# Placement of semaphore waits in the cross-attention batch loop on the GpSimd and Vector engines

A Trainium2 kernel in raw Bass, reviewed for correctness before it was run.

## The reference

~~~python
import numpy as np
import jax
import jax.numpy as jnp
def _softmax(x, axis=-1):
    return jax.nn.softmax(x, axis=axis)
def _gelu(x):
    return jax.nn.gelu(x, approximate=True)
def _silu(x):
    return jax.nn.silu(x)
def _sigmoid(x):
    return jax.nn.sigmoid(x)
def _layernorm(x, axis=-1, eps=1e-05):
    m = jnp.mean(x, axis=axis, keepdims=True)
    v = jnp.var(x, axis=axis, keepdims=True)
    return (x - m) / jnp.sqrt(v + eps)
def _scatter_add(tgt, idx, src, axis=0):
    return tgt.at[idx].add(src)
def _segment_sum(src, seg, n):
    return jax.ops.segment_sum(src, seg, n)
kernel_name = 'mk_perceiver_d1_seqx_r8_f74ceb'
def setup_inputs(seed: int=0):
    np.random.seed(seed)
    _w = jnp.asarray
    def _rec_inputs():
        import jax
        import jax.numpy as jnp
        _rk = jax.random.key(seed)
        x = 7.22e-05 + 1 * jax.random.normal(jax.random.fold_in(_rk, 1), (128, 32, 128), jnp.float32)
        _lenS = 32 - jax.random.randint(jax.random.fold_in(_rk, 7), (128,), 0, max(1, 32 // 4) + 1, jnp.int32)
        _lenS2 = 257 - jax.random.randint(jax.random.fold_in(_rk, 8), (128,), 0, max(1, 257 // 4) + 1, jnp.int32)
        _ctx_1024P = jax.random.normal(jax.random.fold_in(_rk, 11), (128, 16, 128), jnp.float32)
        _ctx_1024c = jax.random.dirichlet(jax.random.fold_in(_rk, 511), 0.3 * jnp.ones((16,), jnp.float32), (128, 257))
        _ctx_1024t = jnp.einsum('bsk,bkd->bsd', _ctx_1024c, _ctx_1024P)
        _ctx_1024t = _ctx_1024t * jax.lax.rsqrt(jnp.mean(jnp.square(_ctx_1024t)) + 1e-12) * 0.953939
        ctx_1024 = 4.13588e-05 + 0.999923 * (_ctx_1024t + 0.3 * jax.random.normal(jax.random.fold_in(_rk, 611), (128, 257, 128), jnp.float32))
        _validS = jnp.arange(32)[None, :] < _lenS[:, None]
        _validS2 = jnp.arange(257)[None, :] < _lenS2[:, None]
        _causal = jnp.tril(jnp.ones((32, 32), dtype=bool))
        mask_BxSxS2_ik1 = jnp.where(jnp.broadcast_to(_validS2[:, None, :], (128, 32, 257)), 1, 0).astype(jnp.int32)
        return (x, ctx_1024, mask_BxSxS2_ik1)
    x, ctx_1024, mask_BxSxS2_ik1 = _rec_inputs()
    def _L0_xattn_setup():
        import jax, jax.numpy as jnp
        import numpy as np
        HID = 128
        HEADS = 16
        HEAD_DIM = HID // HEADS
        def _split_heads(x, W, b):
            B, S, _ = x.shape
            y = x @ W + b
            return y.reshape(B, S, HEADS, HEAD_DIM).transpose(0, 2, 1, 3)
        key = jax.random.key(seed)
        ks = jax.random.split(key, 12)
        B, S = (4, 256)
        inp = {'query': jax.random.normal(ks[0], (B, S, HID), dtype=jnp.float32), 'key': jax.random.normal(ks[1], (B, S, HID), dtype=jnp.float32), 'value': jax.random.normal(ks[2], (B, S, HID), dtype=jnp.float32), 'mask': jax.random.randint(ks[3], (B, S, S), 0, 2, dtype=jnp.int32), 'Wq': jax.random.normal(ks[4], (HID, HID), dtype=jnp.float32) * (1.0 / np.sqrt(HID)), 'bq': jnp.zeros((HID,), dtype=jnp.float32), 'Wk': jax.random.normal(ks[5], (HID, HID), dtype=jnp.float32) * (1.0 / np.sqrt(HID)), 'bk': jnp.zeros((HID,), dtype=jnp.float32), 'Wv': jax.random.normal(ks[6], (HID, HID), dtype=jnp.float32) * (1.0 / np.sqrt(HID)), 'bv': jnp.zeros((HID,), dtype=jnp.float32), 'Wo': jax.random.normal(ks[7], (HID, HID), dtype=jnp.float32) * (1.0 / np.sqrt(HID)), 'bo': jnp.zeros((HID,), dtype=jnp.float32)}
        return inp
    _L0_xattn_all = _L0_xattn_setup()
    _L0_xattn_in = {k: v for k, v in _L0_xattn_all.items() if k in ('Wq', 'bq', 'Wk', 'bk', 'Wv', 'bv', 'Wo', 'bo')}
    del _L0_xattn_all
    def _L0_attn_setup():
        import jax, jax.numpy as jnp
        import numpy as np
        D_MODEL = 128
        N_HEAD = 16
        N_KV_HEAD = 4
        HEAD_DIM = D_MODEL // N_HEAD
        N_GROUP = N_HEAD // N_KV_HEAD
        ROPE_BASE = 10000.0
        ROPE_DIM = HEAD_DIM
        def _rope_tables(seq_len, dtype):
            half = ROPE_DIM // 2
            inv_freq = 1.0 / ROPE_BASE ** (jnp.arange(0, half, dtype=jnp.float32) * 2.0 / ROPE_DIM)
            pos = jnp.arange(seq_len, dtype=jnp.float32)
            freqs = pos[:, None] * inv_freq[None, :]
            return (jnp.cos(freqs).astype(dtype), jnp.sin(freqs).astype(dtype))
        def _apply_rope(t):
            S = t.shape[2]
            cos, sin = _rope_tables(S, t.dtype)
            half = ROPE_DIM // 2
            t1 = t[..., :half]
            t2 = t[..., half:ROPE_DIM]
            rot = jnp.concatenate([t1 * cos - t2 * sin, t1 * sin + t2 * cos], axis=-1)
            if ROPE_DIM < t.shape[-1]:
                rot = jnp.concatenate([rot, t[..., ROPE_DIM:]], axis=-1)
            return rot
        key = jax.random.key(seed)
        ks = jax.random.split(key, 5)
        B, S = (1, 512)
        sd = 1.0 / np.sqrt(D_MODEL)
        x = jax.random.normal(ks[0], (B, S, D_MODEL), dtype=jnp.float32)
        w_q = jax.random.normal(ks[1], (D_MODEL, N_HEAD * HEAD_DIM), dtype=jnp.float32) * sd
        w_k = jax.random.normal(ks[2], (D_MODEL, N_KV_HEAD * HEAD_DIM), dtype=jnp.float32) * sd
        w_v = jax.random.normal(ks[3], (D_MODEL, N_KV_HEAD * HEAD_DIM), dtype=jnp.float32) * sd
        w_o = jax.random.normal(ks[4], (D_MODEL, D_MODEL), dtype=jnp.float32) * sd
        return {'x': x, 'w_q': w_q, 'w_k': w_k, 'w_v': w_v, 'w_o': w_o}
    _L0_attn_all = _L0_attn_setup()
    _L0_attn_in = {k: v for k, v in _L0_attn_all.items() if k in ('w_q', 'w_k', 'w_v', 'w_o')}
    del _L0_attn_all
    def _L0_ffn_setup():
        import jax, jax.numpy as jnp
        import numpy as np
        key = jax.random.key(seed)
        k0, k1, k2, k3 = jax.random.split(key, 4)
        B, S, D, F, E = (8, 256, 128, 256, 8)
        x = jax.random.normal(k0, (B, S, D), dtype=jnp.float32)
        Wg = jax.random.normal(k1, (D, E), dtype=jnp.float32) * 0.02
        W1 = jax.random.normal(k2, (E, D, F), dtype=jnp.float32) * 0.02
        W2 = jax.random.normal(k3, (E, F, D), dtype=jnp.float32) * 0.02
        return {'x': x, 'Wg': Wg, 'W1': W1, 'W2': W2}
    _L0_ffn_all = _L0_ffn_setup()
    _L0_ffn_in = {k: v for k, v in _L0_ffn_all.items() if k in ('Wg', 'W1', 'W2')}
    del _L0_ffn_all
    return {'x': x, 'ctx_1024': ctx_1024, 'mask_BxSxS2_ik1': mask_BxSxS2_ik1, 'L0_xattn_Wq': _L0_xattn_in['Wq'], 'L0_xattn_bq': _L0_xattn_in['bq'], 'L0_xattn_Wk': _L0_xattn_in['Wk'], 'L0_xattn_bk': _L0_xattn_in['bk'], 'L0_xattn_Wv': _L0_xattn_in['Wv'], 'L0_xattn_bv': _L0_xattn_in['bv'], 'L0_xattn_Wo': _L0_xattn_in['Wo'], 'L0_xattn_bo': _L0_xattn_in['bo'], 'L0_attn_w_q': _L0_attn_in['w_q'], 'L0_attn_w_k': _L0_attn_in['w_k'], 'L0_attn_w_v': _L0_attn_in['w_v'], 'L0_attn_w_o': _L0_attn_in['w_o'], 'L0_ffn_Wg': _L0_ffn_in['Wg'], 'L0_ffn_W1': _L0_ffn_in['W1'], 'L0_ffn_W2': _L0_ffn_in['W2']}
def reference(x, ctx_1024, mask_BxSxS2_ik1, L0_xattn_Wq, L0_xattn_bq, L0_xattn_Wk, L0_xattn_bk, L0_xattn_Wv, L0_xattn_bv, L0_xattn_Wo, L0_xattn_bo, L0_attn_w_q, L0_attn_w_k, L0_attn_w_v, L0_attn_w_o, L0_ffn_Wg, L0_ffn_W1, L0_ffn_W2):
    import jax
    import jax.numpy as jnp
    def _L0_xattn_ref(query, key, value, mask, Wq, bq, Wk, bk, Wv, bv, Wo, bo):
        import jax, jax.numpy as jnp
        import numpy as np
        HID = 128
        HEADS = 16
        HEAD_DIM = HID // HEADS
        def _split_heads(x, W, b):
            B, S, _ = x.shape
            y = x @ W + b
            return y.reshape(B, S, HEADS, HEAD_DIM).transpose(0, 2, 1, 3)
        B, S, _ = query.shape
        Q = _split_heads(query, Wq, bq)
        K = _split_heads(key, Wk, bk)
        V = _split_heads(value, Wv, bv)
        scale = 1.0 / jnp.sqrt(jnp.asarray(HEAD_DIM, dtype=Q.dtype))
        energy = jnp.einsum('bhqd,bhkd->bhqk', Q, K) * scale
        m = mask[:, None, :, :]
        energy = jnp.where(m == 0, jnp.asarray(-1000000000.0, dtype=energy.dtype), energy)
        attn = jax.nn.softmax(energy, axis=-1)
        out = jnp.einsum('bhqk,bhkd->bhqd', attn, V)
        out = out.transpose(0, 2, 1, 3).reshape(B, S, HID)
        return out @ Wo + bo
    def _L0_attn_ref(x, w_q, w_k, w_v, w_o):
        import jax, jax.numpy as jnp
        import numpy as np
        D_MODEL = 128
        N_HEAD = 16
        N_KV_HEAD = 4
        HEAD_DIM = D_MODEL // N_HEAD
        N_GROUP = N_HEAD // N_KV_HEAD
        ROPE_BASE = 10000.0
        ROPE_DIM = HEAD_DIM
        def _rope_tables(seq_len, dtype):
            half = ROPE_DIM // 2
            inv_freq = 1.0 / ROPE_BASE ** (jnp.arange(0, half, dtype=jnp.float32) * 2.0 / ROPE_DIM)
            pos = jnp.arange(seq_len, dtype=jnp.float32)
            freqs = pos[:, None] * inv_freq[None, :]
            return (jnp.cos(freqs).astype(dtype), jnp.sin(freqs).astype(dtype))
        def _apply_rope(t):
            S = t.shape[2]
            cos, sin = _rope_tables(S, t.dtype)
            half = ROPE_DIM // 2
            t1 = t[..., :half]
            t2 = t[..., half:ROPE_DIM]
            rot = jnp.concatenate([t1 * cos - t2 * sin, t1 * sin + t2 * cos], axis=-1)
            if ROPE_DIM < t.shape[-1]:
                rot = jnp.concatenate([rot, t[..., ROPE_DIM:]], axis=-1)
            return rot
        B, S, _ = x.shape
        q = (x @ w_q).reshape(B, S, N_HEAD, HEAD_DIM).transpose(0, 2, 1, 3)
        k = (x @ w_k).reshape(B, S, N_KV_HEAD, HEAD_DIM).transpose(0, 2, 1, 3)
        v = (x @ w_v).reshape(B, S, N_KV_HEAD, HEAD_DIM).transpose(0, 2, 1, 3)
        q = _apply_rope(q)
        k = _apply_rope(k)
        k = jnp.repeat(k, N_GROUP, axis=1)
        v = jnp.repeat(v, N_GROUP, axis=1)
        scale = 1.0 / jnp.sqrt(jnp.asarray(HEAD_DIM, dtype=x.dtype))
        scores = jnp.einsum('bhqd,bhkd->bhqk', q, k) * scale
        attn = jax.nn.softmax(scores, axis=-1)
        out = jnp.einsum('bhqk,bhkd->bhqd', attn, v)
        out = out.transpose(0, 2, 1, 3).reshape(B, S, D_MODEL)
        return out @ w_o
    def _L0_ffn_ref(x, Wg, W1, W2):
        import jax, jax.numpy as jnp
        import numpy as np
        B, S, D = x.shape
        E = Wg.shape[1]
        T = B * S
        cap = max(1, T // E)
        xt = x.reshape(T, D)
        logits = xt @ Wg
        probs = jax.nn.softmax(logits, axis=-1)
        pT = probs.T
        _, top_idx = jax.lax.top_k(pT, cap)
        sel = jnp.zeros((E, T), dtype=bool).at[jnp.arange(E)[:, None], top_idx].set(True)
        masked = jnp.where(sel, pT, -jnp.inf)
        assigned = sel.any(axis=0)
        tok2exp = jnp.where(assigned, jnp.argmax(masked, axis=0), jnp.argmax(pT, axis=0))
        weights = jnp.take_along_axis(probs, tok2exp[:, None], axis=1)[:, 0]
        out = jnp.zeros_like(xt)
        for e in range(E):
            gate = jnp.where(tok2exp == e, weights, 0.0)
            h = jax.nn.gelu(xt @ W1[e], approximate=False) @ W2[e]
            out = out + gate[:, None] * h
        return out.reshape(B, S, D)
    x = x + _L0_xattn_ref(_layernorm(x, axis=-1), ctx_1024, ctx_1024, mask_BxSxS2_ik1, L0_xattn_Wq, L0_xattn_bq, L0_xattn_Wk, L0_xattn_bk, L0_xattn_Wv, L0_xattn_bv, L0_xattn_Wo, L0_xattn_bo)
    x = x + _L0_attn_ref(_layernorm(x, axis=-1), L0_attn_w_q, L0_attn_w_k, L0_attn_w_v, L0_attn_w_o)
    x = x + _L0_ffn_ref(_layernorm(x, axis=-1), L0_ffn_Wg, L0_ffn_W1, L0_ffn_W2)
    return x
_drawn_inputs = setup_inputs
def setup_inputs(seed=0):
    import zlib
    import numpy as np
    out = dict(_drawn_inputs(seed))
    spreads = {'L0_xattn_bq': (0.0, 0.307),
     'L0_xattn_bk': (0.0, 0.8),
     'L0_xattn_bv': (0.0, 0.1),
     'L0_xattn_bo': (0.0, 0.1)}
    factors = {'L0_ffn_Wg': 8.0, 'L0_ffn_W1': 8.0, 'L0_ffn_W2': 8.0}
    for name, (base, spread) in spreads.items():
        noise = np.random.default_rng([zlib.crc32(name.encode()), seed]).standard_normal(out[name].shape)
        drawn = base * np.exp(spread * noise) if base else spread * noise
        out[name] = jnp.asarray(drawn.astype(out[name].dtype))
    for name, factor in factors.items():
        out[name] = (out[name] * factor).astype(out[name].dtype)
    return out
~~~

## The kernel before

This version passed the check below.

Parts that the change does not touch are left out, as marked.

~~~python
from contextlib import ExitStack
import numpy as np
import concourse.bass as bass
from concourse import mybir
F32 = mybir.dt.float32
I32 = mybir.dt.int32
ALU = mybir.AluOpType
ACT = mybir.ActivationFunctionType
AX_X = mybir.AxisListType.X
P = 128
HD = 8
NG = 4
SQ = 32
BT = P // SQ
BIG = float(2.0 ** 100)
EPS = 1e-5
def shape_constants(B, S):
    c = np.arange(P)
    one = np.float32
    out = {}
    out["ident"] = np.eye(P, dtype=one)
    out["headmask"] = (((c % 32) // HD)[:, None] == np.arange(4)[None, :]).astype(one)
# ... lines 23 to 36 left out
_CONSTS = ["ident", "headmask", "ownhead", "groupmask", "quadmask", "rope", "same_expert", "earlier_tile", "rank"]
def perceiver_block(nc, x, ctx_in, mask, Wq, bq, Wk, bk, Wv, bv, Wo, bo,
                    w_q, w_k, w_v, w_o, Wg, W1, W2,
                    c_ident, c_head, c_own, c_group, c_quad, c_rope, c_same, c_earlier, c_rank, out):
    NB, S, D = x.shape
    S2 = ctx_in.shape[1]
    T = NB * S
    NT = T // P
    KC = (S2 - 1) // P
    E, F = Wg.shape[1], W1.shape[2]
    FC = F // P
    CAP = max(1, T // E)
    assert (D, S, NB % BT, S2 - KC * P, E) == (P, SQ, 0, 1, 8)
    SCALE = 1.0 / float(np.sqrt(np.float32(HD)))
    HALVES = NT // 16
    with ExitStack() as ctx:
        def sb(name, shape, dt=F32):
            return ctx.enter_context(nc.sbuf_tensor(name, shape, dt))
        def sem(name):
            return ctx.enter_context(nc.semaphore(name))
        psum = [ctx.enter_context(nc.psum_tensor(f"bank{i}", [P, 512], F32)) for i in range(8)]
        ident = sb("ident", [P, P])
        headmask = sb("headmask", [P, 4])
        ownhead = sb("ownhead", [P, 16])
        groupmask = sb("groupmask", [4, P])
        quadmask = sb("quadmask", [P, 4])
        rope = sb("rope", [P, 2, S])
        same = sb("same", [P, P])
        earlier = sb("earlier", [P, P])
        rank = sb("rank", [P, 8])
        wq_s = sb("wq_s", [P, P])
        wk_s = sb("wk_s", [P, P])
        wv_s = sb("wv_s", [P, P])
        wo_s = sb("wo_s", [P, P])
        bias = sb("bias", [P, 3])
        bo_s = sb("bo_s", [1, P])
        brow = sb("brow", [1, P])
        ones1 = sb("ones1", [1, P])
        sw_q = sb("sw_q", [P, P])
        sw_k = sb("sw_k", [P, NG * HD])
        sw_v = sb("sw_v", [P, NG * HD])
        sw_o = sb("sw_o", [P, P])
        wqk = sb("wqk", [P, 4, P])
        wg_s = sb("wg_s", [P, E])
        w1_s = sb("w1_s", [P, E, F])
        w2_s = sb("w2_s", [P, E, FC, P])
        X = sb("X", [P, NT, P])
        QT = sb("QT", [P, T])
        OT = sb("OT", [P, T])
        XTT = QT
        stats = sb("stats", [P, NT, 6])
        mv = sb("mv", [P, NT, 2])
        std = sb("std", [P, NT])
        rstd = sb("rstd", [P, NT])
        RSUM = sb("RSUM", [P, NT, BT, NG])
        RIN = sb("RIN", [P, 4, NT, NG])
        xn = sb("xn", [P, 4, P])
        xg = sb("xg", [P, 2, 512])
        CX = sb("CX", [P, BT, KC, P])
        CXE = sb("CXE", [1, BT, P])
        MK = sb("MK", [P, BT, S2], I32)
        MB = sb("MB", [P, 2, S2])
        CT = sb("CT", [P, 2, S2])
        KT = sb("KT", [P, 2, S2])
        VT = sb("VT", [P, BT, KC * P])
        VE = sb("VE", [4, BT, P])
        QB = sb("QB", [P, 2, NG * 4, SQ])
        SM = sb("SM", [P, NG, S2])
        MN = sb("MN", [P, NG])
        PR = sb("PR", [P, 2, NG, S2])
        PT = sb("PT", [P, 2, KC * P])
        PTE = sb("PTE", [4, 2, P])
        OM = sb("OM", [P, 2, 4, SQ])
        RIE = sb("RIE", [P, 2, P])
        OTN = sb("OTN", [P, 2, P])
        xt = sb("xt", [P, 4, P])
        TQ = sb("TQ", [P, 4, 4, P])
        QKR = sb("QKR", [P, 4, 2, P])
        KB = sb("KB", [P, 4, BT, NG, SQ])
        VB = sb("VB", [P, 4, BT, NG, HD])
        SX = sb("SX", [P, 4, 16, SQ])
        smx = sb("smx", [P, 4, 16])
        ssum = sb("ssum", [P, 4, 16])
        sinv = sb("sinv", [P, 4, 16])
        SP = sb("SP", [P, 4, BT, P])
        SO = sb("SO", [P, 4, P])
        PRB = sb("PRB", [P, NT, E])
        rmx = sb("rmx", [P, NT])
        PRT = sb("PRT", [P, HALVES, P])
        cmp_ = sb("cmp", [P, HALVES, P])
        cnt = sb("cnt", [P, 1])
        thr = sb("thr", [P, 1], I32)
        thr_try = sb("thr_try", [P, 1], I32)
        bit_ok = sb("bit_ok", [P, 1], I32)
        GT = sb("GT", [P, HALVES, P])
        EQ = sb("EQ", [P, HALVES, P])
        PFX = sb("PFX", [P, HALVES, P])
        tot = sb("tot", [P, 2])
        need = sb("need", [P, 2])
        SEL = sb("SEL", [P, NT, E])
        KEY = sb("KEY", [P, NT, E])
        RT = sb("RT", [P, NT, E])
        any_ = sb("any_", [P, NT])
        GATE = sb("GATE", [P, NT, E])
        HT = sb("HT", [P, 2, FC, 512])
        zero_row = sb("zero_row", [P, P])
        warm = sb("warm", [1, 1])
        ld_x = sem("ld_x")
        ld_w = sem("ld_w")
        ld_ffn = sem("ld_ffn")
        dve_c = sem("dve_c")
        n0_std = sem("n0_std")
        n0_rstd = sem("n0_rstd")
        n0_xn = sem("n0_xn")
        n0_tr = sem("n0_tr")
        n0_xt = sem("n0_xt")
        n0_q = sem("n0_q")
        n0_qt = sem("n0_qt")
        warm_ok = sem("warm_ok")
        NLX = 4
        ld_ctx = [sem(f"ld_ctx{b}") for b in range(BT)]
        ld_mask = [sem(f"ld_mask{b}") for b in range(BT)]
        pe_l = sem("pe_l")
        pe_k = sem("pe_k")
        pe_v = sem("pe_v")
        pe_s = sem("pe_s")
        pe_t = sem("pe_t")
        pe_a = sem("pe_a")
        ev_l = sem("ev_l")
        ev_k = sem("ev_k")
        ev_v = sem("ev_v")
        ev_t = sem("ev_t")
        ev_o = sem("ev_o")
        dve_om = sem("dve_om")
        dve_min = sem("dve_min")
        act_exp = sem("act_exp")
        pool_q = sem("pool_q")
        pool_m = sem("pool_m")
        pe_rs = sem("pe_rs")
        dve_rs = sem("dve_rs")
        pool_r = sem("pool_r")
        pe_r = sem("pe_r")
        dve_otn = sem("dve_otn")
        pe_x1 = sem("pe_x1")
        dve_x1 = sem("dve_x1")
        dve_st1 = sem("dve_st1")
        brow_pe = sem("brow_pe")
        brow_ok = sem("brow_ok")
        n1_std = sem("n1_std")
        n1_rstd = sem("n1_rstd")
        a_xn = sem("a_xn")
        a_tr = sem("a_tr")
        a_xt = sem("a_xt")
        a_pj = sem("a_pj")
        a_tq = sem("a_tq")
        a_qk = sem("a_qk")
        a_vb = sem("a_vb")
        a_kb = sem("a_kb")
        a_s = sem("a_s")
        a_mx = sem("a_mx")
        a_sx = sem("a_sx")
        a_ex = sem("a_ex")
        a_sum = sem("a_sum")
        a_inv = sem("a_inv")
        a_pn = sem("a_pn")
        a_pt = sem("a_pt")
        a_sp = sem("a_sp")
        a_o = sem("a_o")
        a_so = sem("a_so")
        a_wo = sem("a_wo")
        a_x2 = sem("a_x2")
        a_st = sem("a_st")
        wqk_ok = sem("wqk_ok")
        n2_std = sem("n2_std")
        n2_rstd = sem("n2_rstd")
        r_xn = sem("r_xn")
        r_tr = sem("r_tr")
        r_xt = sem("r_xt")
        r_xtt = sem("r_xtt")
        r_lg = sem("r_lg")
        r_cp = sem("r_cp")
        t_act = sem("t_act")
        t_exp = sem("t_exp")
        t_pe = sem("t_pe")
        t_dve = sem("t_dve")
        t_done = sem("t_done")
        f_h = sem("f_h")
        f_g = sem("f_g")
        f_y = sem("f_y")
        f_x = sem("f_x")
        st_out = sem("st_out")
        block = ctx.enter_context(nc.Block())
        x_tiles = x.rearrange("(i b) s d -> (b s) i d", b=BT)
        out_tiles = out.rearrange("(i b) s d -> (b s) i d", b=BT)
        bits = list(range(29, -1, -1))
        def mm(o, l, r, start=True, stop=True):
            return nc.tensor.matmul(o, l, r, start=start, stop=stop, skip_group_check=True)
        def tr(o, i, n=P):
# ... lines 235 to 238 left out
        NW = 16 * (len(small) + 6 + 3 + 1)
        @block.sync
        def _(sp):
            for j in range(NLX):
                n = NT // NLX
                sp.dma_start(X[:, j * n:(j + 1) * n, :], x_tiles[:, j * n:(j + 1) * n, :]).then_inc(ld_x, 16)
            def load_batch(i, b, first):
                if not first:
                    sp.wait_ge(pe_l, i * BT + (b - BT + 1))
                sp.dma_start(CX[:, b, :, :], ctx_in[bass.ds(i * BT + b, 1), 0:KC * P, :]
                             .rearrange("a (j p) c -> p (a j) c", p=P)).then_inc(ld_ctx[b], 16)
                sp.dma_start(CXE[0:1, b, :], ctx_in[bass.ds(i * BT + b, 1), KC * P, :]).then_inc(ld_ctx[b], 16)
                if not first:
                    sp.wait_ge(pool_m, i * BT + (b - BT + 1))
                for r in range(4):
                    sp.dma_start(MK[r * SQ:(r + 1) * SQ, b, :],
                                 mask[bass.ds(i * BT + b, 1), :, :].rearrange("a q k -> (a q) k"))\
                        .then_inc(ld_mask[b], 16)
            for b in range(BT):
                load_batch(0, b, True)
# ... lines 259 to 268 left out
        def _(act):
            for dst, src in small:
                act.dma_start(dst[:, :], src).then_inc(ld_w, 16)
            for j, bvec in enumerate((bq, bk, bv)):
                act.dma_start(bias[:, j:j + 1], bvec.rearrange("(c a) -> c a", a=1)).then_inc(ld_w, 16)
            act.dma_start(bo_s[:, :], bo.rearrange("(a c) -> a c", a=1)).then_inc(ld_w, 16)
            act.dma_start(rope[:, :, :], c_rope.rearrange("p (a s) -> p a s", a=2)).then_inc(ld_w, 16)
            for g in range(NG):
                act.dma_start(sw_o[g * 32:(g + 1) * 32, :],
                              w_o.rearrange("(k g d) c -> g k d c", k=NG, g=4)[g]).then_inc(ld_w, 16)
            act.dma_start(brow[:, :], bo.rearrange("(a c) -> a c", a=1)).then_inc(ld_w, 16)
            act.wait_ge(warm_ok, 1)
            act.wait_ge(n0_std, 1)
            nc.scalar.activation(std[:, :], std[:, :], ACT.Sqrt).then_inc(n0_rstd, 1)
            with act.Fori(0, NT // 8) as i:
                for h in range(2):
                    act.wait_ge(n0_tr, i * 2 + (h + 1))
                    nc.scalar.activation(xg[:, h, :], psum[h][:, :], ACT.Copy).then_inc(n0_xt, 1)
            def evac_ctx(n, b):
                act.wait_ge(pe_l, n + 1)
                nc.scalar.activation(CT[:, b % 2, :], psum[0][:, 0:S2], ACT.Copy).then_inc(ev_l, 1)
            def evac_k(n, b):
                act.wait_ge(pe_k, n + 1)
                nc.scalar.activation(KT[:, b % 2, :], psum[1][:, 0:S2], ACT.Identity,
                                     bias=bias[:, 1:2]).then_inc(ev_k, 1)
            def exp_group(n, i, b, g):
                act.wait_ge(dve_min, 4 * n + (g + 1))
                nc.scalar.activation(PR[:, b % 2, g, :], SM[:, g, :], ACT.Exp, bias=MN[:, g:g + 1], scale=-1.0,
                                     accum_out=RSUM[:, bass.ds(i, 1), b, g:g + 1].rearrange("p a g -> p (a g)"))\
                    .then_inc(act_exp, 1)
            def batch(i, b, more):
                n = i * BT + b
                exp_group(n, i, b, 0)
                if more:
                    evac_ctx(n + 1, b + 1)
                exp_group(n, i, b, 1)
                if more:
                    evac_k(n + 1, b + 1)
                exp_group(n, i, b, 2)
                exp_group(n, i, b, 3)
            nc.scalar.activation(warm[:, :], warm[:, :], ACT.Exp)
            evac_ctx(0, 0)
            evac_k(0, 0)
            with act.Fori(0, NT - 1) as i:
                for b in range(BT):
                    batch(i, b, True)
            for b in range(BT):
                batch(NT - 1, b, b < BT - 1)
            act.wait_ge(n1_std, 1)
            nc.scalar.activation(std[:, :], std[:, :], ACT.Sqrt).then_inc(n1_rstd, 1)
            nc.scalar.activation(warm[:, :], warm[:, :], ACT.Exp)
            with act.Fori(0, NT // 4) as i:
                for j in range(4):
                    act.wait_ge(a_tr, i * 4 + (j + 1))
                    nc.scalar.activation(xt[:, j, :], psum[j][:, 0:P], ACT.Copy).then_inc(a_xt, 1)
                for j in range(4):
                    act.wait_ge(a_sx, i * 4 + (j + 1))
                    nc.scalar.activation(SX[:, j, :, :], SX[:, j, :, :], ACT.Exp, scale=SCALE).then_inc(a_ex, 1)
                for j in range(4):
                    act.wait_ge(a_pt, i * 4 + (j + 1))
                    nc.scalar.activation(SP[:, j, :, :].rearrange("p b k -> p (b k)"), psum[4 + j][:, :],
                                         ACT.Copy).then_inc(a_sp, 1)
                for j in range(4):
                    act.wait_ge(a_o, i * 4 + (j + 1))
                    nc.scalar.activation(SO[:, j, :], psum[j][:, 0:P], ACT.Copy).then_inc(a_so, 1)
            act.wait_ge(n2_std, 1)
            nc.scalar.activation(std[:, :], std[:, :], ACT.Sqrt).then_inc(n2_rstd, 1)
            with act.Fori(0, NT // 8) as i:
                for h in range(2):
                    act.wait_ge(r_tr, i * 2 + (h + 1))
                    nc.scalar.activation(xg[:, h, :], psum[h][:, :], ACT.Copy).then_inc(r_xt, 1)
            act.wait_ge(t_act, 1)
            nc.scalar.activation(PRB[:, :, :], PRB[:, :, :], ACT.Exp).then_inc(t_exp, 1)
            nc.scalar.activation(warm[:, :], warm[:, :], ACT.Gelu)
            with act.Fori(0, NT // 4) as i:
                for e in range(E):
                    for j in range(FC):
                        act.wait_ge(f_h, i * (E * FC) + (e * FC + j + 1))
                        if j == 0 and e >= 2:
                            act.wait_ge(f_y, i * E + (e - 1))
                        nc.scalar.activation(HT[:, e % 2, j, :], psum[2 * (e % 2) + j][:, :], ACT.Gelu)\
                            .then_inc(f_g, 1)
        @block.gpsimd
        def _(pool):
            nc.gpsimd.memset(warm[:, :], 0.0).then_inc(warm_ok, 1)
            nc.gpsimd.memset(ones1[:, :], 1.0)
            nc.gpsimd.memset(zero_row[:, :], 0.0)
            pool.wait_ge(ld_w, NW)
            pool.wait_ge(n0_qt, NT // 4)
            def batch(i, b, first):
                n = i * BT + b
                if not first:
                    pool.wait_ge(pe_s, 4 * n - 4)
                nc.gpsimd.tensor_tensor(
                    QB[:, b % 2, :, :],
                    QT[:, bass.ds(n * SQ, SQ)].rearrange("p (a q) -> p a q", a=1).broadcast_to([P, 16, SQ]),
                    ownhead[:, :].rearrange("p (a h) -> p h a", a=1).broadcast_to([P, 16, SQ]),
                    ALU.mult).then_inc(pool_q, 1)
                pool.wait_ge(n0_qt, NT // 4)
                pool.wait_ge(ld_mask[b], 64 * i + 64)
                if not first:
                    pool.wait_ge(dve_min, 4 * n - 4)
                nc.gpsimd.tensor_scalar(MB[:, b % 2, :], MK[:, b, :], 0.0, BIG, ALU.is_equal, ALU.mult)\
                    .then_inc(pool_m, 1)
            for b in range(BT):
                batch(0, b, b < 2)
            with pool.Fori(1, NT) as i:
                for b in range(BT):
                    batch(i, b, False)
            pool.wait_ge(dve_rs, 1)
            with pool.Fori(0, NT // 2) as i:
                for h in range(2):
                    pool.wait_ge(pe_r, i * 2)
                    nc.gpsimd.tensor_copy(
                        RIE[:, h, :].rearrange("p (g k d) -> p g k d", g=NG, k=4),
                        RIN[:, :, bass.ds(i * 2 + h, 1), :].rearrange("p k a g -> p g k a")
                        .broadcast_to([P, NG, 4, HD])).then_inc(pool_r, 1)
            with pool.Fori(0, NT // 4) as i:
                for j in range(4):
                    pool.wait_ge(a_qk, i * 4 + (j + 1))
                    for b in range(BT):
                        ins = nc.gpsimd.tensor_tensor(
                            KB[:, j, b, :, :],
                            QKR[:, j, 1, b * SQ:(b + 1) * SQ].rearrange("p (a q) -> p a q", a=1)
                            .broadcast_to([P, NG, SQ]),
                            headmask[:, :].rearrange("p (a h) -> p h a", a=1).broadcast_to([P, NG, SQ]),
                            ALU.mult)
                    ins.then_inc(a_kb, 1)
                for j in range(4):
                    pool.wait_ge(a_inv, i * 4 + (j + 1))
                    nc.gpsimd.tensor_tensor(
                        SX[:, j, :, :], SX[:, j, :, :],
                        sinv[:, j, :].rearrange("p (n a) -> p n a", a=1).broadcast_to([P, 16, SQ]),
                        ALU.mult).then_inc(a_pn, 1)
            with pool.Fori(0, NT // 8) as i:
                for h in range(2):
                    pool.wait_ge(r_xt, i * 2 + (h + 1))
                    nc.gpsimd.tensor_copy(XTT[:, bass.ds((i * 2 + h) * 512, 512)], xg[:, h, :])\
                        .then_inc(r_xtt, 1)
        @block.tensor
        def _(pe):
            pe.wait_ge(ld_w, NW)
            def project_q(g, h, prev):
                pe.wait_ge(n0_xt, g + 1)
                if not prev:
                    pe.wait_ge(n0_qt, g - 1)
                mm(psum[2 + h][:, :], wq_s[:, :], xg[:, h, :]).then_inc(n0_q, 1)
            with pe.Fori(0, NT // 8) as i:
                for h in range(2):
                    for j in range(4):
                        pe.wait_ge(n0_xn, i * 8 + (h * 4 + j + 1))
                        if j == 0:
                            last = None
                        last = tr(psum[h][:, j * P:(j + 1) * P], xn[:, j, :])
                        if j == 3:
                            last.then_inc(n0_tr, 1)
                    pe.wait_ge(n0_xt, i * 2 + (h + 1))
                    pe.wait_ge(n0_qt, i * 2 + h)
                    mm(psum[2 + h][:, :], wq_s[:, :], xg[:, h, :]).then_inc(n0_q, 1)
            def ctx_transpose(n, i, b, first):
                pe.wait_ge(ld_ctx[b % BT], 32 * i + 32)
                if not first:
                    pe.wait_ge(ev_v, n)
                for j in range(KC):
                    tr(psum[0][:, j * P:(j + 1) * P], CX[:, b % BT, j, :])
                tr(psum[0][:, KC * P:S2], CXE[0:1, b % BT, :], 1).then_inc(pe_l, 1)
            def keys(n, b, first):
                pe.wait_ge(ev_l, n + 1)
                if not first:
                    pe.wait_ge(ev_k, n)
                mm(psum[1][:, 0:S2], wk_s[:, :], CT[:, b % 2, :]).then_inc(pe_k, 1)
            def values(n, b):
                pe.wait_ge(ev_l, n + 1)
                for j in range(KC):
                    mm(psum[0][:, j * P:(j + 1) * P], CT[:, b % 2, j * P:(j + 1) * P], wv_s[:, :])
                mm(psum[0][0:4, KC * P:KC * P + P], CT[:, b % 2, KC * P:S2].broadcast_to([P, 4]), wv_s[:, :])\
                    .then_inc(pe_v, 1)
            def energy(n, b, g, first):
                if g == 0:
                    pe.wait_ge(ev_k, n + 1)
                    pe.wait_ge(pool_q, n + 1)
                if not (first and g < 2):
                    pe.wait_ge(dve_min, 4 * n + (g - 1))
                mm(psum[2 + g % 2][:, 0:S2], QB[:, b % 2, 4 * g:4 * g + 4, :].rearrange("p h q -> p (h q)"),
                   KT[:, b % 2, :]).then_inc(pe_s, 1)
            def turn(m, b, g, first):
                if g == 0:
                    pe.wait_ge(act_exp, 4 * m + 4)
                if not (first and g < 2):
                    pe.wait_ge(ev_t, 4 * m + (g - 1))
                bank = psum[4 + g % 2]
                if g == 0:
# ... lines 461 to 463 left out
                last.then_inc(pe_t, 1)
            def attend_last_key(m, q, b, first):
                pe.wait_ge(ev_t, 4 * m + 1)
                pe.wait_ge(ev_v, m + 1)
                if b % 2 == 0 and not first:
                    pe.wait_ge(ev_o, q - 1)
                col = (b % 2) * P
# ... lines 471 to 479 left out
            def step(i, b, prev, more, first_tile, second_tile_start):
# ... lines 481 to 509 left out
                if prev:
                    attend(m, pb, 3)
            pe.wait_ge(n0_qt, NT // 4)
            ctx_transpose(0, 0, 0, True)
            keys(0, 0, True)
# ... lines 515 to 614 left out
            pe.wait_ge(t_dve, 2 + nb)
            mm(psum[2][:, 0:1], same[:, :], cnt[:, :]).then_inc(t_pe, 1)
            pe.wait_ge(t_dve, 3 + nb)
            for a in range(HALVES):
                for c in range(a + 1):
                    last = mm(psum[3][:, a:a + 1], earlier[:, :] if c == a else same[:, :], tot[:, c:c + 1],
                              start=(c == 0), stop=(c == a))
            last.then_inc(t_pe, 1)
            pe.wait_ge(t_dve, 4 + nb)
            for a in range(HALVES):
                last = tr(psum[0][:, a * P:(a + 1) * P], GT[:, a, :])
            last.then_inc(t_pe, 1)
            pe.wait_ge(ld_ffn, 32)
            pe.wait_ge(r_xtt, NT // 4)
            pe.wait_ge(t_done, 1)
            def hidden(i, e, wait):
                for j in range(FC):
                    if wait:
                        pe.wait_ge(f_g, i * (E * FC) + ((e - 2) * FC + j + 1))
                    mm(psum[2 * (e % 2) + j][:, :], w1_s[:, e, j * P:(j + 1) * P],
                       XTT[:, bass.ds(i * 512, 512)]).then_inc(f_h, 1)
            def expand(i, e, wait):
                pe.wait_ge(f_g, i * (E * FC) + (e * FC + FC))
                if wait:
                    pe.wait_ge(f_x, i * (4 * E) + (4 * (e - 2) + 4))
                for t in range(4):
                    for j in range(FC):
                        last = mm(psum[4 + e % 2][:, t * P:(t + 1) * P], HT[:, e % 2, j, t * P:(t + 1) * P],
                                  w2_s[:, e, j, :], start=(j == 0), stop=(j == FC - 1))
                last.then_inc(f_y, 1)
            with pe.Fori(0, NT // 4) as i:
                hidden(i, 0, False)
                for e in range(E):
                    if e + 1 < E:
                        hidden(i, e + 1, e + 1 >= 2)
                    expand(i, e, e >= 2)
                pe.wait_ge(f_x, i * (4 * E) + 4 * E)
        @block.vector
        def _(dve):
            V = nc.vector
            chain = [0]
            def link(ins):
                chain[0] += 1
                ins.then_inc(dve_c, 1)
                dve.wait_ge(dve_c, chain[0])
            def moments_to_rstd(st_sem, rs_sem):
                me, mo = stats[:, :, 1], stats[:, :, 4]
                link(V.tensor_tensor(mv[:, :, 0], me, mo, ALU.add))
                link(V.tensor_scalar(mv[:, :, 0], mv[:, :, 0], 0.5, None, ALU.mult))
                link(V.tensor_tensor(mv[:, :, 1], me, mv[:, :, 0], ALU.subtract))
                link(V.tensor_tensor(mv[:, :, 1], mv[:, :, 1], mv[:, :, 1], ALU.mult))
                link(V.tensor_tensor(std[:, :], stats[:, :, 2], stats[:, :, 5], ALU.add))
                link(V.tensor_scalar(std[:, :], std[:, :], 1.0 / D, EPS, ALU.mult, ALU.add))
                V.tensor_tensor(std[:, :], std[:, :], mv[:, :, 1], ALU.add).then_inc(st_sem, 1)
                dve.wait_ge(rs_sem, 1)
                link(V.reciprocal(rstd[:, :], std[:, :]))
            def normalise(dst, src, tile):
                return V.tensor_scalar(dst, src,
                                       mv[:, bass.ds(tile, 1), 0], rstd[:, bass.ds(tile, 1)],
                                       ALU.subtract, ALU.mult)
            link(V.memset(thr[:, :], 0))
            for q in range(NLX):
                dve.wait_ge(ld_x, 16 * NLX) if q == 0 else None
            with dve.Fori(0, NT) as i:
                V.bn_stats(stats[:, bass.ds(i, 1), :].rearrange("p a s -> p (a s)"),
                           X[:, bass.ds(i, 1), :].rearrange("p a c -> p (a c)")).then_inc(dve_st1, 1)
            dve.wait_ge(dve_st1, NT)
            moments_to_rstd(n0_std, n0_rstd)
            dve.wait_ge(ld_w, NW)
            qv = sw_q[:, :].rearrange("p (k g a f) -> p g k a f", k=NG, g=4, a=2)
            kv = sw_k[:, :].rearrange("p (k a f) -> p k a f", k=NG, a=2)
            for g in range(4):
                for a in range(2):
                    for w, s in ((0, a), (1, 1 - a)):
                        dst = wqk[:, w, g * 32:(g + 1) * 32].rearrange("p (k a f) -> p k a f", k=NG, a=2)
                        V.tensor_copy(dst[:, :, a, :], qv[:, g, :, s, :])
                        dst = wqk[:, 2 + w, g * 32:(g + 1) * 32].rearrange("p (k a f) -> p k a f", k=NG, a=2)
                        last = V.tensor_copy(dst[:, :, a, :], kv[:, :, s, :])
            last.then_inc(wqk_ok, 1)
            with dve.Fori(0, NT // 8) as i:
                for h in range(2):
                    dve.wait_ge(n0_tr, i * 2 + h)
                    for j in range(4):
                        t = i * 8 + (h * 4 + j)
                        normalise(xn[:, j, :], X[:, bass.ds(t, 1), :].rearrange("p a c -> p (a c)"), t)\
                            .then_inc(n0_xn, 1)
                    dve.wait_ge(n0_q, i * 2 + (h + 1))
                    V.tensor_scalar(QT[:, bass.ds((i * 2 + h) * 512, 512)], psum[2 + h][:, :],
                                    bias[:, 0:1], -SCALE, ALU.add, ALU.mult).then_inc(n0_qt, 1)
            def mask_min(n, b, g, first):
                dve.wait_ge(n0_qt, NT // 4)
                dve.wait_ge(pe_s, 4 * n + (g + 1))
                if g == 0:
                    dve.wait_ge(pool_m, n + 1)
                if not first:
                    dve.wait_ge(act_exp, 4 * n + (g - 3))
                V.tensor_tensor_reduce(SM[:, g, :], psum[2 + g % 2][:, 0:S2], MB[:, b % 2, :], 1.0, float(3e38),
                                       ALU.add, ALU.min, MN[:, g:g + 1]).then_inc(dve_min, 1)
            def evac_turned(m, b, g, first):
                dve.wait_ge(pe_t, 4 * m + (g + 1))
                if not (first and g < 2):
                    dve.wait_ge(pe_a, 4 * m + (g - 1))
                if g == 0:
                    V.tensor_copy(PTE[:, b % 2, :], psum[4][0:4, KC * P:KC * P + P])
                V.tensor_copy(PT[:, g % 2, :], psum[4 + g % 2][:, 0:KC * P]).then_inc(ev_t, 1)
            def evac_values(n, b):
                dve.wait_ge(pe_v, n + 1)
                V.tensor_copy(VT[:, b, :], psum[0][:, 0:KC * P])
                V.tensor_tensor(VE[:, b, :], psum[0][0:4, KC * P:KC * P + P], groupmask[:, :], ALU.mult)\
                    .then_inc(ev_v, 1)
            def evac_out(q, bank):
                dve.wait_ge(pe_a, 8 * q + 8)
                for s in range(2):
                    V.tensor_tensor(OM[:, s, :, :],
                                    psum[bank][:, s * P:(s + 1) * P].rearrange("p (h q) -> p h q", h=4),
                                    headmask[:, :].rearrange("p (a h) -> p h a", a=1).broadcast_to([P, 4, SQ]),
                                    ALU.mult).then_inc(dve_om, 1)
                dve.wait_ge(dve_om, 2 * q + 2)
                V.tensor_reduce(OT[:, bass.ds(q * 2 * SQ, 2 * SQ)].rearrange("p (s q) -> p s q", s=2),
                                OM[:, :, :, :].rearrange("p s h q -> p s q h"), AX_X, ALU.add)\
                    .then_inc(ev_o, 1)
            def batch(i, b, prev, more, first_tile):
                n = i * BT + b
                m, pb = n - 1, (b - 1) % BT
                mask_min(n, b, 0, first_tile and b == 0)
                if b % 2 == 1 and (b == 3 or not first_tile):
                    evac_out(i * 2 + (b - 3) // 2, 6 + (b // 2 + 1) % 2)
                if prev:
                    evac_turned(m, pb, 0, first_tile and b == 1)
                mask_min(n, b, 1, first_tile and b == 0)
                if prev:
                    evac_turned(m, pb, 1, first_tile and b == 1)
                mask_min(n, b, 2, first_tile and b == 0)
                if prev:
                    evac_turned(m, pb, 2, False)
                mask_min(n, b, 3, first_tile and b == 0)
                if prev:
                    evac_turned(m, pb, 3, False)
                if more:
                    evac_values(n + 1, (b + 1) % BT)
            evac_values(0, 0)
            for b in range(BT):
                batch(0, b, b > 0, True, True)
            with dve.Fori(1, NT - 1) as i:
                for b in range(BT):
                    batch(i, b, True, True, False)
            for b in range(BT):
                batch(NT - 1, b, True, b < BT - 1, False)
            for g in range(NG):
                evac_turned(NB - 1, BT - 1, g, False)
            evac_out(NB // 2 - 1, 7)
            dve.wait_ge(pe_rs, 1)
            for k in range(4):
                last = V.reciprocal(RIN[:, k, :, :].rearrange("p i g -> p (i g)"), psum[k][:, 0:NT * NG])
            last.then_inc(dve_rs, 1)
            dve.wait_ge(brow_pe, 1)
            V.tensor_tensor(brow[:, :], brow[:, :], psum[4][0:1, 0:P], ALU.add).then_inc(brow_ok, 1)
            dve.wait_ge(ev_o, NB // 2)
            with dve.Fori(0, NT // 2) as i:
                for h in range(2):
                    dve.wait_ge(pe_r, i * 2 + (h + 1))
                    V.tensor_tensor(OTN[:, h, :], OT[:, bass.ds((i * 2 + h) * P, P)], psum[h][:, 0:P],
                                    ALU.mult).then_inc(dve_otn, 1)
                for h in range(2):
                    dve.wait_ge(pe_x1, i * 2 + (h + 1))
                    xi = X[:, bass.ds(i * 2 + h, 1), :].rearrange("p a c -> p (a c)")
                    V.tensor_tensor(xi, xi, psum[2 + h][:, 0:P], ALU.add).then_inc(dve_x1, 1)
                for h in range(2):
                    dve.wait_ge(dve_x1, i * 2 + (h + 1))
                    V.bn_stats(stats[:, bass.ds(i * 2 + h, 1), :].rearrange("p a s -> p (a s)"),
                               X[:, bass.ds(i * 2 + h, 1), :].rearrange("p a c -> p (a c)")).then_inc(dve_st1, 1)
            dve.wait_ge(dve_st1, 2 * NT)
            moments_to_rstd(n1_std, n1_rstd)
            with dve.Fori(0, NT // 4) as i:
                for j in range(4):
                    t = i * 4 + j
                    normalise(xn[:, j, :], X[:, bass.ds(t, 1), :].rearrange("p a c -> p (a c)"), t)\
                        .then_inc(a_xn, 1)
                for j in range(4):
                    dve.wait_ge(a_pj, i * 4 + (j + 1))
                    for w in range(2):
                        V.tensor_tensor(
                            TQ[:, j, w::2, :].rearrange("p w (b s) -> p w b s", b=BT),
                            psum[4 + j][:, :].rearrange("p (w b s) -> p w b s", w=4, b=BT)[:, w::2],
                            rope[:, w, :].rearrange("p (c d s) -> p c d s", c=1, d=1)
                            .broadcast_to([P, 2, BT, SQ]), ALU.mult).then_inc(a_tq, 1)
                    V.tensor_tensor(VB[:, j, :, :, :],
# ... lines 802 to 908 left out
_INS = ["x", "ctx_1024", "mask_BxSxS2_ik1", "L0_xattn_Wq", "L0_xattn_bq", "L0_xattn_Wk", "L0_xattn_bk",
        "L0_xattn_Wv", "L0_xattn_bv", "L0_xattn_Wo", "L0_xattn_bo", "L0_attn_w_q", "L0_attn_w_k",
        "L0_attn_w_v", "L0_attn_w_o", "L0_ffn_Wg", "L0_ffn_W1", "L0_ffn_W2"]
def kernel(**inputs):
# ... lines 913 to 916 left out
    for name in _INS:
        a = np.ascontiguousarray(inputs[name])
        arrays["in_" + name] = a
        args.append(nc.dram_tensor("in_" + name, a.shape, mybir.dt.from_np(a.dtype), kind="ExternalInput").ap())
    B, S, D = inputs["x"].shape
    table = shape_constants(B, S)
    for name in _CONSTS:
        a = np.ascontiguousarray(table[name])
        arrays["const_" + name] = a
        args.append(nc.dram_tensor("const_" + name, a.shape, F32, kind="ExternalInput").ap())
    args.append(nc.dram_tensor("out", (B, S, D), F32, kind="ExternalOutput").ap())
# ... lines 928 to 931 left out
~~~

## The change

The change tidies how the cross-attention batches wait. On GpSimd every wait of a batch now stands in front of the `QB` product, so the mask scaling into `MB` follows with no wait between the two instructions. On the Vector engine `mask_min` drops a wait on `n0_qt` that is already satisfied, and a one-element memset of a new scratch tile `waited` takes the remaining waits, so `tensor_tensor_reduce` follows directly behind it. The arithmetic is meant to stay as it was.

~~~diff
--- before.py
+++ after.py
@@ -140,8 +140,9 @@
         GATE = sb("GATE", [P, NT, E])
         HT = sb("HT", [P, 2, FC, 512])
         zero_row = sb("zero_row", [P, P])
         warm = sb("warm", [1, 1])
+        waited = sb("waited", [1, 1])
         ld_x = sem("ld_x")
         ld_w = sem("ld_w")
         ld_ffn = sem("ld_ffn")
         dve_c = sem("dve_c")
@@ -358,17 +359,15 @@
             def batch(i, b, first):
                 n = i * BT + b
                 if not first:
                     pool.wait_ge(pe_s, 4 * n - 4)
+                    pool.wait_ge(dve_min, 4 * n - 4)
+                pool.wait_ge(ld_mask[b], 64 * i + 64)
                 nc.gpsimd.tensor_tensor(
                     QB[:, b % 2, :, :],
                     QT[:, bass.ds(n * SQ, SQ)].rearrange("p (a q) -> p a q", a=1).broadcast_to([P, 16, SQ]),
                     ownhead[:, :].rearrange("p (a h) -> p h a", a=1).broadcast_to([P, 16, SQ]),
                     ALU.mult).then_inc(pool_q, 1)
-                pool.wait_ge(n0_qt, NT // 4)
-                pool.wait_ge(ld_mask[b], 64 * i + 64)
-                if not first:
-                    pool.wait_ge(dve_min, 4 * n - 4)
                 nc.gpsimd.tensor_scalar(MB[:, b % 2, :], MK[:, b, :], 0.0, BIG, ALU.is_equal, ALU.mult)\
                     .then_inc(pool_m, 1)
             for b in range(BT):
                 batch(0, b, b < 2)
@@ -701,14 +700,14 @@
                     dve.wait_ge(n0_q, i * 2 + (h + 1))
                     V.tensor_scalar(QT[:, bass.ds((i * 2 + h) * 512, 512)], psum[2 + h][:, :],
                                     bias[:, 0:1], -SCALE, ALU.add, ALU.mult).then_inc(n0_qt, 1)
             def mask_min(n, b, g, first):
-                dve.wait_ge(n0_qt, NT // 4)
                 dve.wait_ge(pe_s, 4 * n + (g + 1))
                 if g == 0:
                     dve.wait_ge(pool_m, n + 1)
                 if not first:
                     dve.wait_ge(act_exp, 4 * n + (g - 3))
+                V.memset(waited[:, :], 0.0)
                 V.tensor_tensor_reduce(SM[:, g, :], psum[2 + g % 2][:, 0:S2], MB[:, b % 2, :], 1.0, float(3e38),
                                        ALU.add, ALU.min, MN[:, g:g + 1]).then_inc(dve_min, 1)
             def evac_turned(m, b, g, first):
                 dve.wait_ge(pe_t, 4 * m + (g + 1))
~~~

## The check

The check is the build for the chip, then a run in the instruction-level simulator with its race detector on. The run must end, and the outputs must be finite and agree with the reference within bounds. The ways it can end:

A. it passes
B. a data race: two accesses to the same memory (SBUF, PSUM or DRAM) that nothing orders, a PSUM bank conflict among them
C. a semaphore race: a wait that different increments can meet, or an increment or clear that is not ordered with a wait and can change what the wait sees
D. deadlock or hang: instructions wait on each other for ever, whether the build finds the cycle, the simulator stops, or the run times out
E. NaN or inf turns up in an output or on the way
F. wrong values: finite, but they differ from the reference by more than the check allows
G. a read of memory that was never written or still holds another tile's data, or an access out of bounds
H. the build refuses the kernel: no space, an operand or instruction that the hardware rules do not allow, or a check of the builder such as low-precision accumulation
I. the chip stops the program with an error

## The review, before the run

Sizes: NB=128, S=32, NT=32, BT=4, S2=257, KC=2, and n = 4i+b.

**Deadlock through the earlier GpSimd waits (first risk).** `QB` of batch n now also waits for `dve_min >= 4n-4` and `ld_mask[b] >= 64i+64`.
- The only consumer of `pool_q` n+1 is `energy(n, b, 0)`. Outside the first batch it itself waits for `dve_min >= 4n-1`, which is stronger than 4n-4. Everything the Vector engine needs to reach 4n-4 must therefore already precede that energy in PE order.
- Batches 0 and 1 are `first` and take no `dve_min` wait. Batch 2 needs 4, which is all of batch 0. That needs `pe_s` 1 to 4 and `pool_m` 1, and neither depends on batch 2.
- Mask n is loaded after `pe_l >= n-3` and `pool_m >= n-3`, which concern batches up to n-4. GpSimd has finished those before batch n. No cycle closes.

**QB and MB reuse.** Both alternate on `b % 2`.
- `QB` of n overwrites n-2. `pe_s >= 4n-4` covers all four energies of n-2.
- `MB` of n overwrites n-2. `dve_min >= 4n-4` covers its four reductions.
- A wait ahead of `QB` also holds back the later `MB` instruction, because it is next on the same in-order queue. Moving the waits up can only strengthen the order.

**MK.** Four DMAs of 16 make 64 per tile on `ld_mask[b]`. The next load into the slot waits for `pool_m`, incremented by the instruction that reads `MK`. This is unchanged.

**Removed `n0_qt` waits.**
- On GpSimd, `pool.wait_ge(n0_qt, NT // 4)` remains before the first batch. The count is final there: 4 trips times 2 gives 8 = NT/4. `QT` is therefore complete before any `QB` product.
- On the Vector engine, `n0_qt` is that engine's own increment, and `mask_min` does not read `QT`.
- Banks 2 and 3 were read by the `QT` evacuation. PE writes them again only after its own `pe.wait_ge(n0_qt, NT // 4)`.

**mask_min operands.** The `pe_s`, `pool_m` and `act_exp` waits remain and now precede the memset, so the reduction behind it is still ordered after them. `SM[:, g]` and `MN` are rewritten only after `act_exp >= 4n+g-3`, which is the exponential that read the previous batch's group.

**The `waited` tile (least trust).** 128 x 4 = 512 memsets write the same element, with no increment of their own. In most groups no semaphore chain orders memset k before k+1: `pe_s` for k+1 proves only that reduction k-1 finished.
- Both writes are on one in-order engine, nothing reads the tile, and the value is always 0.
- The passing code already relies on in-order Vector completion. The `PTE` copy has no increment and is published by the following `PT` copy's `ev_t`. `VT` is published by the `VE` product's `ev_v`.
- Under that rule, two writes on the same queue are ordered. The same-engine hazard the Trainium skill warns of ("VectorE: DVE Perf Modes") is read-after-write, which does not arise here. A detector that also demanded a semaphore for write-after-write would report this spot.

**Space and legality.** The listed tiles sum to about 190 KiB per partition, under the roughly 208 KiB usable ("SBUF — State Buffer"). One more element fits. A [1,1] fp32 Vector memset starting at partition 0 is ordinary, and GpSimd already does the same on `warm`.

**Semaphore counts.** No increment was added or removed. `pool_q`, `pool_m` and `dve_min` keep 1, 1 and 4 per batch, so the later waits in the PE, ACT and SP code shown still match.

**Numerics and uninitialised reads.** No operand or constant changes, and `waited` is write-only.

Chances: A 82%, B 10%, C 2%, D 2%, E 0.5%, F 1%, G 0.5%, H 1.5%, I 0.5%.

Forecast: A.

## The result

The version failed with a data race.

~~~text
RaceCondition: Single-core race (core 0)
WRITE(waited) without proper synchronization with prior op WRITE(waited) which is DVE instruction #116, but this WRITE is only synchronized with DVE instructions through #115.
Prior Instruction I-2532 : DVE Memset wait:S[pool_m]>=1 out=[dt.float32@waited_set:[[1, 1], [1, 1]]] mode=Const constant=0 
Current Instruction I-2535 : DVE Memset wait:S[pe_s]>=2 out=[dt.float32@waited_set:[[1, 1], [1, 1]]] mode=Const constant=0 
~~~

## The repair

A later version passed the same check. Against the failing version:

~~~diff
--- before.py
+++ after.py
@@ -135,19 +135,19 @@
         need = sb("need", [P, 2])
         SEL = sb("SEL", [P, NT, E])
         KEY = sb("KEY", [P, NT, E])
         RT = sb("RT", [P, NT, E])
         any_ = sb("any_", [P, NT])
         GATE = sb("GATE", [P, NT, E])
         HT = sb("HT", [P, 2, FC, 512])
         zero_row = sb("zero_row", [P, P])
         warm = sb("warm", [1, 1])
-        waited = sb("waited", [1, 1])
+        waited = sb("waited", [1, NG])
         ld_x = sem("ld_x")
         ld_w = sem("ld_w")
         ld_ffn = sem("ld_ffn")
         dve_c = sem("dve_c")
         n0_std = sem("n0_std")
         n0_rstd = sem("n0_rstd")
         n0_xn = sem("n0_xn")
         n0_tr = sem("n0_tr")
         n0_xt = sem("n0_xt")
@@ -700,19 +700,19 @@
                     dve.wait_ge(n0_q, i * 2 + (h + 1))
                     V.tensor_scalar(QT[:, bass.ds((i * 2 + h) * 512, 512)], psum[2 + h][:, :],
                                     bias[:, 0:1], -SCALE, ALU.add, ALU.mult).then_inc(n0_qt, 1)
             def mask_min(n, b, g, first):
                 dve.wait_ge(pe_s, 4 * n + (g + 1))
                 if g == 0:
                     dve.wait_ge(pool_m, n + 1)
                 if not first:
                     dve.wait_ge(act_exp, 4 * n + (g - 3))
-                V.memset(waited[:, :], 0.0)
+                V.memset(waited[:, g:g + 1], 0.0)
                 V.tensor_tensor_reduce(SM[:, g, :], psum[2 + g % 2][:, 0:S2], MB[:, b % 2, :], 1.0, float(3e38),
                                        ALU.add, ALU.min, MN[:, g:g + 1]).then_inc(dve_min, 1)
             def evac_turned(m, b, g, first):
                 dve.wait_ge(pe_t, 4 * m + (g + 1))
                 if not (first and g < 2):
                     dve.wait_ge(pe_a, 4 * m + (g - 1))
                 if g == 0:
                     V.tensor_copy(PTE[:, b % 2, :], psum[4][0:4, KC * P:KC * P + P])
                 V.tensor_copy(PT[:, g % 2, :], psum[4 + g % 2][:, 0:KC * P]).then_inc(ev_t, 1)
~~~

## Which parts matter

Each of these was run through the same check:

- only the part of the repair at lines 144 to 144 (from `waited = sb("waited", [1, 1])`) of the failing version: failed with a data race, as before
- only the part of the repair at lines 709 to 709 (from `V.memset(waited[:, :], 0.0)`) of the failing version: was refused by the build ("IndexError: slice (Some(1), Some(2), None) for dimension 1 is out of range [0, 1] for [1, 1] /   line 651, in perceiver_block: @block.vector /   line 756, in _: batch(0, b, b > 0, True, True)")

## Why

**Fault.** `V.memset(waited[:, :], 0.0)` in `mask_min` writes the same single element in every group of every batch. It has no increment of its own, and in most groups, the first two among them, nothing waits for one memset before the next writes that element again.

**How the message comes about.** The first two memsets already collide. The Vector code runs `evac_values(0, 0)` and then batch 0. With i = 0 and b = 0, n is 0, `first` is true and there is no previous batch to evacuate, so groups 0 and 1 follow each other directly.

- Group 0 waits for `pe_s >= 1` and `pool_m >= 1`, then runs memset and reduction. The tool's prior instruction, with `wait:S[pool_m]>=1`, is this memset.
- Group 1 waits only for `pe_s >= 2`, then runs its memset. This is the tool's current instruction.

`pe_s >= 2` comes from `energy(0, 0, 1)`. Under `if not (first and g < 2)`, that energy takes no `dve_min` wait. The only increment behind the first memset is the `dve_min` of reduction 0, and the first energy to ask for it is group 2, with `4 * n + (g - 1)` = 1. So group 1's wait carries no news of the first memset. The tool says exactly this: the prior write is #116, and the current one is synchronised only through #115.

Most later groups have the same gap by the waits shown. In groups 1 to 3 the energy behind `pe_s >= 4n+g+1` waits for `dve_min >= 4n+g-1`, so it proves reductions only up to index 4n+g-2. In these groups the memset just before, at index 4n+g-1, is not covered by it. `act_exp >= 4n+g-3` reaches no further than index 4n+g-4.

**Repair.** `V.memset(waited[:, g:g + 1], 0.0)` gives each group its own column, so one element is rewritten only four groups later. The previous writer has index 4n+g-4.
- `act_exp >= 4n+g-3` means that the exponential of that same group has finished.
- That exponential waited for the group's `dve_min`, which the reduction behind the old memset raised.
- The `pe_s` wait covers index 4n+g-4 as well, with at least two groups to spare.

The order is real and comes from semaphores already in the code; the check is not merely silenced. It does rest on the reduction's increment also vouching for the memset ahead of it in the queue, which the passing run accepts.

**Which lines matter.** Both are needed. The wider tile alone fails with a race as before. The sliced memset alone is refused with an `IndexError`, because column 1 does not exist in a `[1, 1]` tile. The slice carries the cure, and the width makes room for it.

The moved GpSimd waits and the dropped `n0_qt` waits have no part in the fault: the repaired version keeps them and passes.

**Not settled.** By the count above, two columns indexed by `g % 2` would also be ordered, as would an increment on the memset that the next memset waits for. Neither was run. How the detector numbers Vector instructions, and which one is #115, is not shown.

## On a chip

No harm is to be expected: by the code every colliding write stores 0.0 and no instruction shown reads `waited`, so the order of two memsets cannot change an output. The Trainium skill's "VectorE: DVE Perf Modes" reports stale data for an unwaited read after a write on that engine and gives no measurement for two writes. That the objection is the checker's alone is therefore read from the code, not measured.

## The review in hindsight

The review found the spot, named it as least trusted and counted correctly for most groups, the first two among them, that "`pe_s` for k+1 proves only that reduction k-1 finished". It then dismissed its own result with "Under that rule, two writes on the same queue are ordered."

The rule was borrowed from `PTE` and `VT`. In those cases an instruction without an increment is published by a later increment on the same queue, and another engine waits for that increment. That shows how completion is counted once a wait exists. It does not show that the next Vector instruction may touch the same bytes with no wait.

The review assumed the second from the first and named no Vector write repeated without a wait. The shown code points the other way. `link` waits on `dve_c` after each chained write to `mv` and `std`, `SM` is rewritten behind `act_exp`, and `PT` alternates two slots behind `pe_a`. None of the Vector code shown rewrites the same bytes on queue order alone.

Asking which wait before group 1 of batch 0 covers the memset of group 0 gives the answer "none", since `energy(0, 0, 1)` skips `dve_min`. With that worked out, 10% for B was too low.

## What to carry to other kernels

When a change adds a scratch write on the Vector engine to a repeated piece of code, treat the scratch as a buffer: find the wait or explicit drain that orders each write after the previous write to the same bytes, even on that one engine and even if nothing reads it. The check here reported two same-engine writes of one constant. Count how far back the existing waits reach and give the scratch enough slots that a rewrite falls inside that reach; where something reads the scratch, check the order of its reads as well. An increment on a later instruction orders nothing until some wait asks for it.
